# Reworked start-up order, a third T slot, all-PE transposes for the second batch, and a last unit split into two column halves

A Trainium2 kernel in raw Bass, reviewed for correctness before it was run.

## The reference

~~~python
import numpy as np
import jax
import jax.numpy as jnp
def _softmax(x, axis=-1):
    return jax.nn.softmax(x, axis=axis)
def _gelu(x):
    return jax.nn.gelu(x, approximate=True)
def _silu(x):
    return jax.nn.silu(x)
def _sigmoid(x):
    return jax.nn.sigmoid(x)
def _layernorm(x, axis=-1, eps=1e-05):
    m = jnp.mean(x, axis=axis, keepdims=True)
    v = jnp.var(x, axis=axis, keepdims=True)
    return (x - m) / jnp.sqrt(v + eps)
def _scatter_add(tgt, idx, src, axis=0):
    return tgt.at[idx].add(src)
def _segment_sum(src, seg, n):
    return jax.ops.segment_sum(src, seg, n)
kernel_name = 'mk_cond_resid_d1_seqx_r2_a8e0ed'
def setup_inputs(seed: int=0):
    np.random.seed(seed)
    _w = jnp.asarray
    def _rec_inputs():
        import jax
        import jax.numpy as jnp
        _rk = jax.random.key(seed)
        x = -0.0001546 + 1 * jax.random.normal(jax.random.fold_in(_rk, 1), (8, 512, 512), jnp.float32)
        _lenS = 512 - jax.random.randint(jax.random.fold_in(_rk, 7), (8,), 0, max(1, 512 // 4) + 1, jnp.int32)
        _lenS2 = 512 - jax.random.randint(jax.random.fold_in(_rk, 8), (8,), 0, max(1, 512 // 4) + 1, jnp.int32)
        itok_B_1_98 = jax.random.randint(jax.random.fold_in(_rk, 11), (8,), 1, 99, jnp.int32)
        return (x, itok_B_1_98)
    x, itok_B_1_98 = _rec_inputs()
    def _L0_cond_setup():
        import jax, jax.numpy as jnp
        import numpy as np
        B = 128
        D = 512
        K = 100
        key = jax.random.key(seed)
        kx, kt, ks = jax.random.split(key, 3)
        x = jax.random.normal(kx, (B, D, D), dtype=jnp.float32)
        T = jax.random.normal(kt, (K, D, D), dtype=jnp.float32)
        fwd_steps = jax.random.randint(ks, (B,), 1, K + 1, dtype=jnp.int64)
        return {'x': x, 'fwd_steps': fwd_steps, 'T': T}
    _L0_cond_all = _L0_cond_setup()
    _L0_cond_in = {k: v for k, v in _L0_cond_all.items() if k in ('T',)}
    del _L0_cond_all
    return {'x': x, 'itok_B_1_98': itok_B_1_98, 'L0_cond_T': _L0_cond_in['T']}
def reference(x, itok_B_1_98, L0_cond_T):
    import jax
    import jax.numpy as jnp
    def _L0_cond_ref(x, fwd_steps, T):
        import jax, jax.numpy as jnp
        import numpy as np
        B = 128
        D = 512
        K = 100
        Tb = T[fwd_steps - 1]
        return jnp.einsum('bij,bjk->bik', Tb, x)
    x = x + _L0_cond_ref(x, itok_B_1_98, L0_cond_T)
    return x
_drawn_inputs = setup_inputs
def setup_inputs(seed=0):
    import zlib
    import numpy as np
    out = dict(_drawn_inputs(seed))
    spreads = {}
    factors = {}
    for name, (base, spread) in spreads.items():
        noise = np.random.default_rng([zlib.crc32(name.encode()), seed]).standard_normal(out[name].shape)
        drawn = base * np.exp(spread * noise) if base else spread * noise
        out[name] = jnp.asarray(drawn.astype(out[name].dtype))
    for name, factor in factors.items():
        out[name] = (out[name] * factor).astype(out[name].dtype)
    return out
~~~

## The kernel before

This version passed the check below.

~~~python
import concourse.bass as bass
from concourse import mybir
from contextlib import ExitStack
def cond_resid(nc, x, itok, T, out):
    fp32 = mybir.dt.float32
    fp32r = mybir.dt.float32r
    ALU = mybir.AluOpType
    COPY = mybir.ActivationFunctionType.Copy
    B, D, _ = x.shape
    K = T.shape[0]
    P = 128
    N = D // P
    Q = 32
    G = P // Q
    UNITS = B * N
    PAIRS = UNITS // 2
    X_SLOTS, T_SLOTS, X_SETS, T_SETS, OUT_SLOTS = 4, 2, 3, 4, 2
    RADIX = 4096.0
    LEAN = 1.0 - 0.5 / RADIX
    BY_PE = [N] + [1] * (B - 1)
    WARM = 6
    x_part = x.rearrange("b (p u) k -> b p u k", u=N)
    out_part = out.rearrange("b (p u) k -> b p u k", u=N)
    T_rows = T.rearrange("t (p n) j -> t p n j", n=N)
    T_part = T.rearrange("t (m q n) (g c) -> t n g q m c", n=N, q=Q, g=G)
    itok_row = itok.rearrange("(a b) -> a b", a=1)
    ctx = ExitStack()
    with ctx:
        sb = lambda name, shape, dt: ctx.enter_context(nc.sbuf_tensor(name, shape, dt))
        ps = lambda name, shape: ctx.enter_context(nc.psum_tensor(name, shape, fp32))
        sem = lambda name: ctx.enter_context(nc.semaphore(name))
        x_sb = [sb(f"x_sb{s}", [P, N, D], fp32) for s in range(X_SLOTS)]
        T_sb = [sb(f"T_sb{s}", [P, N, D], fp32) for s in range(T_SLOTS)]
        xH = [sb(f"xH{s}", [P, N, D], fp32r) for s in range(X_SETS)]
        xL = [sb(f"xL{s}", [P, N, D], fp32r) for s in range(X_SETS)]
        xD = [sb(f"xD{s}", [P, N, D], fp32r) for s in range(X_SETS)]
        TH_r = [sb(f"TH_r{s}", [P, 2, N, P], fp32r) for s in range(T_SETS)]
        TL = [sb(f"TL{s}", [P, 2, N, P], fp32r) for s in range(T_SETS)]
        TD_r = [sb(f"TD_r{s}", [P, 2, N, P], fp32r) for s in range(T_SETS)]
        out_sb = [sb(f"out_sb{s}", [P, N, D], fp32) for s in range(OUT_SLOTS)]
        eye = sb("eye", [P, P], fp32)
        turned = ps("turned", [P, 2, N, P])
        xH_copy = ps("xH_copy", [P, 2, D])
        same = [ps(f"same{i}", [P, D]) for i in range(2)]
        diff = [ps(f"diff{i}", [P, D]) for i in range(2)]
        eye_step = sem("eye_step")
        x_loaded = [sem(f"x_loaded{s}") for s in range(X_SLOTS)]
        first_x_loaded = [sem(f"first_x_loaded{n}") for n in range(N)]
        T_loaded = [[sem(f"T_loaded{s}_{n}") for n in range(N)] for s in range(T_SLOTS)]
        turned_by_pe = sem("turned_by_pe")
        turned_by_dve = sem("turned_by_dve")
        TH_ready = sem("TH_ready")
        TL_ready = sem("TL_ready")
        TD_ready = sem("TD_ready")
        xH_ready = sem("xH_ready")
        xH_copied = sem("xH_copied")
        first_xL_ready = sem("first_xL_ready")
        xL_ready = sem("xL_ready")
        xD_ready = sem("xD_ready")
        same_ready = sem("same_ready")
        seeded = sem("seeded")
        diff_ready = sem("diff_ready")
        sum_ready = sem("sum_ready")
        stored = [sem(f"stored{s}") for s in range(OUT_SLOTS)]
        last_stored = sem("last_stored")
        block = ctx.enter_context(nc.Block())
        def single_units(k):
            return [2, 3] if k == 0 else []
        def T_pairs(k):
            return [p for p in [k + 2] if p < PAIRS]
        def x_halves(k):
            return [h for h in [k + 2] if h < 2 * B]
        def by_pe(U):
            return U % N < BY_PE[U // N]
        def turns_by_pe(U):
            return sum(by_pe(V) for V in range(U))
        def turns_by_dve(U):
            return U - turns_by_pe(U)
        def wait_turned(eng, U):
            eng.wait_ge(turned_by_pe, turns_by_pe(U))
            if turns_by_dve(U):
                eng.wait_ge(turned_by_dve, turns_by_dve(U))
        def wait_T_loaded(eng, U):
            b, n = U // N, U % N
            s = b % T_SLOTS
            before = sum(1 if by_pe(c * N + n) else G for c in range(s, b + 1, T_SLOTS))
            eng.wait_ge(T_loaded[s][n], 16 * before)
        def half(tiles, h):
            return tiles[h // 2 % X_SETS][:, 2 * (h % 2):2 * (h % 2) + 2]
        def load_x(eng, b, tiles=slice(0, N)):
            eng.dma_start(x_sb[b % X_SLOTS][:, tiles], x_part[b, :, tiles]).then_inc(x_loaded[b % X_SLOTS], 16)
        def load_T(eng, t, b):
            s = b % T_SLOTS
            for n in range(N):
                if by_pe(b * N + n):
                    eng.dma_start(T_sb[s][:, n], T_rows[bass.ds(t, 1), :, n].rearrange("a p j -> (a p) j")
                                  ).then_inc(T_loaded[s][n], 16)
                else:
                    for g in range(G):
                        eng.dma_start(T_sb[s][g * Q:(g + 1) * Q, n].rearrange("q (m c) -> q m c", m=G),
                                      T_part[bass.ds(t, 1), n, g].rearrange("a q m c -> (a q) m c")
                                      ).then_inc(T_loaded[s][n], 16)
        def store(eng, b, tiles, done):
            eng.dma_start(out_part[b, :, tiles], out_sb[b % OUT_SLOTS][:, tiles]).then_inc(done, 16)
        def matrix(eng, b):
            t = eng.value_load(itok_row[0:1, bass.ds(b, 1)]) - 1
            t = t + (t < 0) * K
            t = t * (t > 0)
            t = t + (t > K - 1) * (K - 1 - t)
            return eng.snap(t, min_val=0, max_val=K - 1)
        @block.sync
        def _(sp):
            for b in range(B):
                t = matrix(sp, b)
                if b >= T_SLOTS:
                    wait_turned(sp, (b - T_SLOTS + 1) * N)
                load_T(sp, t, b)
            for n in range(2, N):
                sp.wait_ge(sum_ready, (B - 1) * N + n + 1)
                store(sp, B - 1, slice(n, n + 1), last_stored)
            sp.wait_ge(last_stored, 16 * (N - 1))
            for s in range(OUT_SLOTS):
                sp.wait_ge(stored[s], 16 * ((B - 2 - s) // OUT_SLOTS + 1))
        @block.scalar
        def _(act):
            def cut_first_x(u):
                act.wait_ge(first_x_loaded[u], 16)
                nc.scalar.activation(xH[0][:, u], x_sb[0][:, u], COPY, scale=LEAN).then_inc(xH_ready, 1)
            def cut_x_half(h):
                b = h // 2
                act.wait_ge(x_loaded[b % X_SLOTS], 32 if b == 1 else 16 * ((b - 1) // X_SLOTS + 1) + 16 * (b % X_SLOTS == 1))
                if b >= X_SETS:
                    act.wait_ge(same_ready, (b - X_SETS + 1) * N)
                i = 2 * (h % 2)
                nc.scalar.activation(half(xH, h), x_sb[b % X_SLOTS][:, i:i + 2], COPY, scale=LEAN).then_inc(xH_ready, 2)
            def copy_xH_half(h):
                act.wait_ge(xH_ready, 2 * h + 2)
                if h:
                    act.wait_ge(xD_ready, 2 * h)
                nc.scalar.activation(xH_copy[:], half(xH, h).bitcast(fp32), COPY).then_inc(xH_copied, 2)
            def cut_T(U):
                wait_turned(act, U + 1)
                if U >= 2:
                    act.wait_ge(TL_ready, U - 1)
                nc.scalar.activation(TH_r[U // 2][:, U % 2], turned[:, U % 2], COPY, scale=LEAN / RADIX).then_inc(TH_ready, 1)
            def cut_T_pair(p):
                wait_turned(act, 2 * p + 2)
                if p >= T_SETS:
                    act.wait_ge(same_ready, 2 * (p - T_SETS) + 2)
                    act.wait_ge(TD_ready, 2 * (p - T_SETS) + 2)
                nc.scalar.activation(TH_r[p % T_SETS][:], turned[:], COPY, scale=LEAN / RADIX).then_inc(TH_ready, 2)
            def seed(U):
                act.wait_ge(same_ready, U + 1)
                if U >= 2:
                    act.wait_ge(sum_ready, U - 1)
                nc.scalar.activation(diff[U % 2][:], same[U % 2][:], COPY, scale=-(RADIX + 1.0)).then_inc(seeded, 1)
            for n in range(N):
                act.dma_start(x_sb[0][:, n], x_part[0, :, n]).then_inc(first_x_loaded[n], 16)
            for u in range(N):
                cut_first_x(u)
            cut_T(0)
            for i in (0, 2):
                load_x(act, 1, slice(i, i + 2))
            copy_xH_half(0)
            cut_T(1)
            copy_xH_half(1)
            for k in range(PAIRS):
                b = k // 2
                seed(2 * k)
                for U in single_units(k)[:1]:
                    cut_T(U)
                for h in x_halves(k):
                    if k:
                        cut_x_half(h)
                if k % 2 == 0 and b and b + 2 < B:
                    if b >= 2:
                        act.wait_ge(sum_ready, (b - 1) * N)
                    load_x(act, b + 2)
                for p in T_pairs(k):
                    if k:
                        cut_T_pair(p)
                seed(2 * k + 1)
                if k % 2 == 0 and b:
                    act.wait_ge(sum_ready, b * N)
                    store(act, b - 1, slice(0, N), stored[(b - 1) % OUT_SLOTS])
                for U in single_units(k)[1:]:
                    cut_T(U)
                for h in x_halves(k):
                    if not k:
                        cut_x_half(h)
                    copy_xH_half(h)
                for p in T_pairs(k):
                    if not k:
                        cut_T_pair(p)
                if k == 1:
                    load_x(act, 2)
            act.wait_ge(sum_ready, (B - 1) * N + 2)
            store(act, B - 1, slice(0, 2), last_stored)
        @block.gpsimd
        def _(pool):
            nc.gpsimd.memset(eye[:], 0.0).then_inc(eye_step, 1)
            pool.wait_ge(eye_step, 1)
            nc.gpsimd.affine_select(out=eye[:], in_=eye[:], compare_op=ALU.not_equal, fill=1.0,
                                    base=0, pattern=[[-1, P]], channel_multiplier=1).then_inc(eye_step, 1)
            def cut_x_half(h):
                b, i = h // 2, 2 * (h % 2)
                pool.wait_ge(xH_ready, 2 * h + 2)
                nc.gpsimd.tensor_tensor(half(xL, h), x_sb[b % X_SLOTS][:, i:i + 2], half(xH, h).bitcast(fp32),
                                        ALU.subtract).then_inc(xL_ready, 2)
            def cut_T(U):
                pool.wait_ge(TL_ready, U + 1)
                nc.gpsimd.tensor_tensor(TD_r[U // 2][:, U % 2], TH_r[U // 2][:, U % 2].bitcast(fp32),
                                        TL[U // 2][:, U % 2].bitcast(fp32), ALU.subtract).then_inc(TD_ready, 1)
            def cut_T_pair(p):
                s = p % T_SETS
                pool.wait_ge(TL_ready, 2 * p + 2)
                if p >= T_SETS:
                    pool.wait_ge(diff_ready, 2 * (p - T_SETS) + 2)
                nc.gpsimd.tensor_tensor(TD_r[s][:], TH_r[s][:].bitcast(fp32), TL[s][:].bitcast(fp32), ALU.subtract
                                        ).then_inc(TD_ready, 2)
            cut_T(0)
            cut_T(1)
            for k in range(PAIRS):
                for U in single_units(k):
                    cut_T(U)
                for h in x_halves(k):
                    cut_x_half(h)
                for p in T_pairs(k):
                    cut_T_pair(p)
        @block.vector
        def _(dve):
            def first_xL(u):
                dve.wait_ge(xH_ready, u + 1)
                nc.vector.tensor_tensor(xL[0][:, u], x_sb[0][:, u], xH[0][:, u].bitcast(fp32), ALU.subtract
                                        ).then_inc(first_xL_ready, 1)
            def cut_x_half(h):
                if h < 2:
                    dve.wait_ge(first_xL_ready, 2 * h + 2)
                else:
                    dve.wait_ge(xL_ready, 2 * h - N + 2)
                dve.wait_ge(xH_copied, 2 * h + 2)
                if h // 2 >= X_SETS:
                    dve.wait_ge(diff_ready, (h // 2 - X_SETS + 1) * N)
                nc.vector.scalar_tensor_tensor(half(xD, h), half(xL, h).bitcast(fp32), -RADIX, xH_copy[:],
                                               ALU.mult, ALU.add).then_inc(xD_ready, 2)
            def turn(U):
                b, n = U // N, U % N
                wait_T_loaded(dve, U)
                dve.wait_ge(TL_ready, U - 1)
                nc.vector.transpose(turned[:, U % 2].rearrange("p u (m q) -> p m u q", q=Q),
                                    T_sb[b % T_SLOTS][:, n].rearrange("p (m c u) -> p m u c", c=Q, u=N)
                                    ).then_inc(turned_by_dve, 1)
            def turn_pair(p):
                for U in (2 * p, 2 * p + 1):
                    if not by_pe(U):
                        turn(U)
            def cut_T(U):
                dve.wait_ge(TH_ready, U + 1)
                nc.vector.scalar_tensor_tensor(TL[U // 2][:, U % 2], TH_r[U // 2][:, U % 2].bitcast(fp32), -RADIX,
                                               turned[:, U % 2], ALU.mult, ALU.add).then_inc(TL_ready, 1)
            def cut_T_pair(p):
                s = p % T_SETS
                dve.wait_ge(TH_ready, 2 * p + 2)
                nc.vector.scalar_tensor_tensor(TL[s][:], TH_r[s][:].bitcast(fp32), -RADIX, turned[:],
                                               ALU.mult, ALU.add).then_inc(TL_ready, 2)
            def sum_up(U):
                b, n = U // N, U % N
                dve.wait_ge(diff_ready, U + 1)
                if n == 0 and b >= OUT_SLOTS:
                    dve.wait_ge(stored[b % OUT_SLOTS], 16 * (b // OUT_SLOTS))
                nc.vector.tensor_tensor(out_sb[b % OUT_SLOTS][:, n], x_sb[b % X_SLOTS][:, n], diff[U % 2][:],
                                        ALU.subtract).then_inc(sum_ready, 1)
            for u in range(N):
                first_xL(u)
            cut_T(0)
            cut_x_half(0)
            cut_T(1)
            cut_x_half(1)
            for k in range(PAIRS):
                for p in T_pairs(k):
                    if k:
                        turn_pair(p)
                if k:
                    sum_up(2 * k - 1)
                for U in single_units(k)[:1]:
                    cut_T(U)
                for p in T_pairs(k):
                    if k:
                        cut_T_pair(p)
                sum_up(2 * k)
                for U in single_units(k)[1:]:
                    cut_T(U)
                for h in x_halves(k):
                    cut_x_half(h)
                for p in T_pairs(k):
                    if not k:
                        turn_pair(p)
                        cut_T_pair(p)
            sum_up(UNITS - 1)
        @block.tensor
        def _(pe):
            def warm_up():
                for i in range(2):
                    for j in range(N):
                        nc.tensor.matmul(diff[i][:, j * P:(j + 1) * P], eye[:], eye[:], start=(j == 0), stop=(j == N - 1))
                for _ in range(WARM):
                    nc.tensor.matmul(same[1][:, 0:P], eye[:], eye[:], start=True, stop=True)
            def turn(U):
                s, n = U // N % T_SLOTS, U % N
                wait_T_loaded(pe, U)
                if U >= 2:
                    pe.wait_ge(TL_ready, U - 1)
                rows = T_sb[s][:, n].rearrange("p (c j) -> p j c", j=N)
                for j in range(N):
                    done = nc.tensor.transpose(turned[:, U % 2, j], rows[:, j], eye[:])
                done.then_inc(turned_by_pe, 1)
            def turn_pair(p):
                for U in (2 * p, 2 * p + 1):
                    if by_pe(U):
                        turn(U)
            def multiply_same(U):
                b, n = U // N, U % N
                p, i, s = U // 2 % T_SETS, U % 2, b % X_SETS
                if U >= 2:
                    pe.wait_ge(seeded, U - 1)
                pe.wait_ge(TH_ready, U + 1)
                for j in range(N):
                    if n == 0:
                        pe.wait_ge(xH_ready, b * N + j + 1)
                    nc.tensor.matmul(same[U % 2][:], TH_r[p][:, i, j], xH[s][:, j], start=(j == 0), stop=False)
                pe.wait_ge(TL_ready, U + 1)
                for j in range(N):
                    if n == 0 and b == 0:
                        pe.wait_ge(first_xL_ready, j + 1)
                    elif n == 0:
                        pe.wait_ge(xL_ready, (b - 1) * N + j + 1)
                    done = nc.tensor.matmul(same[U % 2][:], TL[p][:, i, j], xL[s][:, j], start=False, stop=(j == N - 1))
                done.then_inc(same_ready, 1)
            def multiply_diff(U):
                b, n = U // N, U % N
                p, i, s = U // 2 % T_SETS, U % 2, b % X_SETS
                pe.wait_ge(seeded, U + 1)
                pe.wait_ge(TD_ready, U + 1)
                for j in range(N):
                    if n == 0:
                        pe.wait_ge(xD_ready, b * N + j + 1)
                    done = nc.tensor.matmul(diff[U % 2][:], TD_r[p][:, i, j], xD[s][:, j], start=False,
                                            stop=(j == N - 1), skip_group_check=True)
                done.then_inc(diff_ready, 1)
            pe.wait_ge(eye_step, 2)
            warm_up()
            turn(0)
            turn(1)
            for k in range(PAIRS):
                for p in T_pairs(k):
                    if k:
                        turn_pair(p)
                multiply_same(2 * k)
                for U in single_units(k)[:1]:
                    turn(U)
                if k:
                    multiply_diff(2 * k - 1)
                multiply_same(2 * k + 1)
                for U in single_units(k)[1:]:
                    turn(U)
                multiply_diff(2 * k)
                for p in T_pairs(k):
                    if not k:
                        turn_pair(p)
            multiply_diff(UNITS - 1)
def kernel(x, itok_B_1_98, L0_cond_T):
    import numpy as np
    import concourse.bacc as bacc
    from concourse.bass_utils import run_bass_kernel_spmd
    nc = bacc.Bacc("TRN2", target_bir_lowering=False, num_devices=1)
    arrays, args = {}, []
    for name, a in (("x", x), ("itok", itok_B_1_98), ("T", L0_cond_T)):
        arrays[name] = np.ascontiguousarray(a)
        args.append(nc.dram_tensor(name, arrays[name].shape, mybir.dt.from_np(arrays[name].dtype),
                                   kind="ExternalInput").ap())
    out = nc.dram_tensor("out", arrays["x"].shape, mybir.dt.float32, kind="ExternalOutput").ap()
    cond_resid(nc, *args, out)
    return run_bass_kernel_spmd(nc, [arrays], core_ids=[0]).results[0]["out"]
~~~

## The change

The revision shortens the two ends of the pipeline. At the start, the second batch's T is also turned by the PE, x[1] is loaded from the sync queue, the xH/xL/xD cuts are interleaved so that the first products start sooner, and extra dummy matmuls keep the PE clock up. At the end, the last unit's diff is computed as two 256-column halves in two PSUM banks, so that the subtraction and store of one half overlap the matmuls of the other. A third T slot lets the T loads run further ahead.

~~~diff
--- before.py
+++ after.py
@@ -13,13 +13,14 @@
     Q = 32
     G = P // Q
     UNITS = B * N
     PAIRS = UNITS // 2
-    X_SLOTS, T_SLOTS, X_SETS, T_SETS, OUT_SLOTS = 4, 2, 3, 4, 2
+    X_SLOTS, T_SLOTS, X_SETS, T_SETS, OUT_SLOTS = 4, 3, 3, 4, 2
     RADIX = 4096.0
     LEAN = 1.0 - 0.5 / RADIX
-    BY_PE = [N] + [1] * (B - 1)
-    WARM = 6
+    BY_PE = [N, N] + [1] * (B - 2)
+    WARM, REWARM = 14, 2
+    HALVES = [slice(0, D // 2), slice(D // 2, D)]
     x_part = x.rearrange("b (p u) k -> b p u k", u=N)
     out_part = out.rearrange("b (p u) k -> b p u k", u=N)
     T_rows = T.rearrange("t (p n) j -> t p n j", n=N)
     T_part = T.rearrange("t (m q n) (g c) -> t n g q m c", n=N, q=Q, g=G)
@@ -42,8 +43,9 @@
         turned = ps("turned", [P, 2, N, P])
         xH_copy = ps("xH_copy", [P, 2, D])
         same = [ps(f"same{i}", [P, D]) for i in range(2)]
         diff = [ps(f"diff{i}", [P, D]) for i in range(2)]
+        last_diff = [diff[(UNITS - 1) % 2], same[UNITS % 2]]
         eye_step = sem("eye_step")
         x_loaded = [sem(f"x_loaded{s}") for s in range(X_SLOTS)]
         first_x_loaded = [sem(f"first_x_loaded{n}") for n in range(N)]
         T_loaded = [[sem(f"T_loaded{s}_{n}") for n in range(N)] for s in range(T_SLOTS)]
@@ -59,18 +61,21 @@
         xD_ready = sem("xD_ready")
         same_ready = sem("same_ready")
         seeded = sem("seeded")
         diff_ready = sem("diff_ready")
+        last_diff_ready = sem("last_diff_ready")
         sum_ready = sem("sum_ready")
         stored = [sem(f"stored{s}") for s in range(OUT_SLOTS)]
         last_stored = sem("last_stored")
         block = ctx.enter_context(nc.Block())
         def single_units(k):
             return [2, 3] if k == 0 else []
         def T_pairs(k):
-            return [p for p in [k + 2] if p < PAIRS]
+            return [p for p in {0: [], 1: [2], 2: [3, 4]}.get(k, [k + 2]) if p < PAIRS]
         def x_halves(k):
             return [h for h in [k + 2] if h < 2 * B]
+        def xD_halves(k):
+            return [h for h in [k + 1] if 2 <= h < 2 * B]
         def by_pe(U):
             return U % N < BY_PE[U // N]
         def turns_by_pe(U):
             return sum(by_pe(V) for V in range(U))
@@ -99,10 +104,10 @@
                     for g in range(G):
                         eng.dma_start(T_sb[s][g * Q:(g + 1) * Q, n].rearrange("q (m c) -> q m c", m=G),
                                       T_part[bass.ds(t, 1), n, g].rearrange("a q m c -> (a q) m c")
                                       ).then_inc(T_loaded[s][n], 16)
-        def store(eng, b, tiles, done):
-            eng.dma_start(out_part[b, :, tiles], out_sb[b % OUT_SLOTS][:, tiles]).then_inc(done, 16)
+        def store(eng, b, tiles, done, cols=slice(0, D)):
+            eng.dma_start(out_part[b, :, tiles, cols], out_sb[b % OUT_SLOTS][:, tiles, cols]).then_inc(done, 16)
         def matrix(eng, b):
             t = eng.value_load(itok_row[0:1, bass.ds(b, 1)]) - 1
             t = t + (t < 0) * K
             t = t * (t > 0)
@@ -114,12 +119,16 @@
                 t = matrix(sp, b)
                 if b >= T_SLOTS:
                     wait_turned(sp, (b - T_SLOTS + 1) * N)
                 load_T(sp, t, b)
-            for n in range(2, N):
-                sp.wait_ge(sum_ready, (B - 1) * N + n + 1)
-                store(sp, B - 1, slice(n, n + 1), last_stored)
-            sp.wait_ge(last_stored, 16 * (N - 1))
+                if b == 0:
+                    for n in range(N):
+                        load_x(sp, 1, slice(n, n + 1))
+            sp.wait_ge(sum_ready, UNITS - 1)
+            store(sp, B - 1, slice(N - 2, N - 1), last_stored)
+            sp.wait_ge(sum_ready, UNITS + 1)
+            store(sp, B - 1, slice(N - 1, N), last_stored, HALVES[1])
+            sp.wait_ge(last_stored, 16 * 4)
             for s in range(OUT_SLOTS):
                 sp.wait_ge(stored[s], 16 * ((B - 2 - s) // OUT_SLOTS + 1))
         @block.scalar
         def _(act):
@@ -127,9 +136,9 @@
                 act.wait_ge(first_x_loaded[u], 16)
                 nc.scalar.activation(xH[0][:, u], x_sb[0][:, u], COPY, scale=LEAN).then_inc(xH_ready, 1)
             def cut_x_half(h):
                 b = h // 2
-                act.wait_ge(x_loaded[b % X_SLOTS], 32 if b == 1 else 16 * ((b - 1) // X_SLOTS + 1) + 16 * (b % X_SLOTS == 1))
+                act.wait_ge(x_loaded[b % X_SLOTS], 64 if b == 1 else 16 * ((b - 1) // X_SLOTS + 1) + 48 * (b % X_SLOTS == 1))
                 if b >= X_SETS:
                     act.wait_ge(same_ready, (b - X_SETS + 1) * N)
                 i = 2 * (h % 2)
                 nc.scalar.activation(half(xH, h), x_sb[b % X_SLOTS][:, i:i + 2], COPY, scale=LEAN).then_inc(xH_ready, 2)
@@ -152,51 +161,53 @@
             def seed(U):
                 act.wait_ge(same_ready, U + 1)
                 if U >= 2:
                     act.wait_ge(sum_ready, U - 1)
-                nc.scalar.activation(diff[U % 2][:], same[U % 2][:], COPY, scale=-(RADIX + 1.0)).then_inc(seeded, 1)
+                if U < UNITS - 1:
+                    nc.scalar.activation(diff[U % 2][:], same[U % 2][:], COPY, scale=-(RADIX + 1.0)).then_inc(seeded, 1)
+                    return
+                act.wait_ge(seeded, U)
+                for bank, cols in zip(last_diff, HALVES):
+                    nc.scalar.activation(bank[:, cols], same[U % 2][:, cols], COPY, scale=-(RADIX + 1.0)).then_inc(seeded, 1)
             for n in range(N):
                 act.dma_start(x_sb[0][:, n], x_part[0, :, n]).then_inc(first_x_loaded[n], 16)
-            for u in range(N):
-                cut_first_x(u)
+            cut_first_x(0)
+            cut_first_x(1)
+            copy_xH_half(0)
+            cut_first_x(2)
+            cut_first_x(3)
             cut_T(0)
-            for i in (0, 2):
-                load_x(act, 1, slice(i, i + 2))
-            copy_xH_half(0)
+            copy_xH_half(1)
             cut_T(1)
-            copy_xH_half(1)
             for k in range(PAIRS):
                 b = k // 2
                 seed(2 * k)
                 for U in single_units(k)[:1]:
                     cut_T(U)
+                for p in T_pairs(k)[:1]:
+                    cut_T_pair(p)
                 for h in x_halves(k):
-                    if k:
-                        cut_x_half(h)
+                    cut_x_half(h)
                 if k % 2 == 0 and b and b + 2 < B:
                     if b >= 2:
                         act.wait_ge(sum_ready, (b - 1) * N)
                     load_x(act, b + 2)
-                for p in T_pairs(k):
-                    if k:
-                        cut_T_pair(p)
                 seed(2 * k + 1)
+                for U in single_units(k)[1:]:
+                    cut_T(U)
                 if k % 2 == 0 and b:
                     act.wait_ge(sum_ready, b * N)
                     store(act, b - 1, slice(0, N), stored[(b - 1) % OUT_SLOTS])
-                for U in single_units(k)[1:]:
-                    cut_T(U)
                 for h in x_halves(k):
-                    if not k:
-                        cut_x_half(h)
                     copy_xH_half(h)
-                for p in T_pairs(k):
-                    if not k:
-                        cut_T_pair(p)
+                for p in T_pairs(k)[1:]:
+                    cut_T_pair(p)
                 if k == 1:
                     load_x(act, 2)
             act.wait_ge(sum_ready, (B - 1) * N + 2)
             store(act, B - 1, slice(0, 2), last_stored)
+            act.wait_ge(sum_ready, UNITS)
+            store(act, B - 1, slice(N - 1, N), last_stored, HALVES[0])
         @block.gpsimd
         def _(pool):
             nc.gpsimd.memset(eye[:], 0.0).then_inc(eye_step, 1)
             pool.wait_ge(eye_step, 1)
@@ -220,12 +231,14 @@
                                         ).then_inc(TD_ready, 2)
             cut_T(0)
             cut_T(1)
             for k in range(PAIRS):
-                for U in single_units(k):
+                for U in single_units(k)[:1]:
                     cut_T(U)
                 for h in x_halves(k):
                     cut_x_half(h)
+                for U in single_units(k)[1:]:
+                    cut_T(U)
                 for p in T_pairs(k):
                     cut_T_pair(p)
         @block.vector
         def _(dve):
@@ -269,42 +282,44 @@
                 if n == 0 and b >= OUT_SLOTS:
                     dve.wait_ge(stored[b % OUT_SLOTS], 16 * (b // OUT_SLOTS))
                 nc.vector.tensor_tensor(out_sb[b % OUT_SLOTS][:, n], x_sb[b % X_SLOTS][:, n], diff[U % 2][:],
                                         ALU.subtract).then_inc(sum_ready, 1)
-            for u in range(N):
-                first_xL(u)
+            first_xL(0)
+            first_xL(1)
+            cut_x_half(0)
+            first_xL(2)
+            first_xL(3)
             cut_T(0)
-            cut_x_half(0)
+            cut_x_half(1)
             cut_T(1)
-            cut_x_half(1)
             for k in range(PAIRS):
-                for p in T_pairs(k):
-                    if k:
-                        turn_pair(p)
+                for p in T_pairs(k)[:1]:
+                    turn_pair(p)
+                for h in xD_halves(k):
+                    cut_x_half(h)
                 if k:
                     sum_up(2 * k - 1)
-                for U in single_units(k)[:1]:
+                for U in single_units(k):
                     cut_T(U)
-                for p in T_pairs(k):
-                    if k:
-                        cut_T_pair(p)
+                for p in T_pairs(k)[:1]:
+                    cut_T_pair(p)
                 sum_up(2 * k)
-                for U in single_units(k)[1:]:
-                    cut_T(U)
-                for h in x_halves(k):
-                    cut_x_half(h)
-                for p in T_pairs(k):
-                    if not k:
-                        turn_pair(p)
-                        cut_T_pair(p)
-            sum_up(UNITS - 1)
+                for p in T_pairs(k)[1:]:
+                    turn_pair(p)
+                    cut_T_pair(p)
+            for i, cols in enumerate(HALVES):
+                dve.wait_ge(last_diff_ready, i + 1)
+                nc.vector.tensor_tensor(out_sb[(B - 1) % OUT_SLOTS][:, N - 1, cols], x_sb[(B - 1) % X_SLOTS][:, N - 1, cols],
+                                        last_diff[i][:, cols], ALU.subtract).then_inc(sum_ready, 1)
         @block.tensor
         def _(pe):
             def warm_up():
                 for i in range(2):
                     for j in range(N):
                         nc.tensor.matmul(diff[i][:, j * P:(j + 1) * P], eye[:], eye[:], start=(j == 0), stop=(j == N - 1))
-                for _ in range(WARM):
+                rewarm(WARM)
+            def rewarm(times):
+                for _ in range(times):
                     nc.tensor.matmul(same[1][:, 0:P], eye[:], eye[:], start=True, stop=True)
             def turn(U):
                 s, n = U // N % T_SLOTS, U % N
                 wait_T_loaded(pe, U)
@@ -346,29 +361,38 @@
                         pe.wait_ge(xD_ready, b * N + j + 1)
                     done = nc.tensor.matmul(diff[U % 2][:], TD_r[p][:, i, j], xD[s][:, j], start=False,
                                             stop=(j == N - 1), skip_group_check=True)
                 done.then_inc(diff_ready, 1)
+            def multiply_last_diff(U):
+                p, i, s = U // 2 % T_SETS, U % 2, U // N % X_SETS
+                pe.wait_ge(seeded, U + 2)
+                pe.wait_ge(TD_ready, U + 1)
+                for bank, cols in zip(last_diff, HALVES):
+                    for j in range(N):
+                        done = nc.tensor.matmul(bank[:, cols], TD_r[p][:, i, j], xD[s][:, j, cols], start=False,
+                                                stop=(j == N - 1), skip_group_check=True)
+                    done.then_inc(last_diff_ready, 1)
             pe.wait_ge(eye_step, 2)
             warm_up()
             turn(0)
+            rewarm(REWARM)
             turn(1)
+            rewarm(REWARM)
             for k in range(PAIRS):
-                for p in T_pairs(k):
-                    if k:
-                        turn_pair(p)
                 multiply_same(2 * k)
                 for U in single_units(k)[:1]:
                     turn(U)
+                for p in T_pairs(k)[:1]:
+                    turn_pair(p)
                 if k:
                     multiply_diff(2 * k - 1)
                 multiply_same(2 * k + 1)
                 for U in single_units(k)[1:]:
                     turn(U)
                 multiply_diff(2 * k)
-                for p in T_pairs(k):
-                    if not k:
-                        turn_pair(p)
-            multiply_diff(UNITS - 1)
+                for p in T_pairs(k)[1:]:
+                    turn_pair(p)
+            multiply_last_diff(UNITS - 1)
 def kernel(x, itok_B_1_98, L0_cond_T):
     import numpy as np
     import concourse.bacc as bacc
     from concourse.bass_utils import run_bass_kernel_spmd
~~~

## The check

The check is the build for the chip, then a run in the instruction-level simulator with its race detector on. The run must end, and the outputs must be finite and agree with the reference within bounds. The ways it can end:

A. it passes
B. a data race: two accesses to the same memory (SBUF, PSUM or DRAM) that nothing orders, a PSUM bank conflict among them
C. a semaphore race: a wait that different increments can meet, or an increment or clear that is not ordered with a wait and can change what the wait sees
D. deadlock or hang: instructions wait on each other for ever, whether the build finds the cycle, the simulator stops, or the run times out
E. NaN or inf turns up in an output or on the way
F. wrong values: finite, but they differ from the reference by more than the check allows
G. a read of memory that was never written or still holds another tile's data, or an access out of bounds
H. the build refuses the kernel: no space, an operand or instruction that the hardware rules do not allow, or a check of the builder such as low-precision accumulation
I. the chip stops the program with an error

## The review, before the run

**Last unit, banks.** `last_diff` is `[diff[1], same[0]]`.
- The seed writes `diff[1][:, :256]` after `sum_ready >= 30`, so `sum_up(29)` has read that bank.
- It writes `same[0][:, 256:]` after `act.wait_ge(seeded, U)` with U = 31, so `seed(30)` has finished reading `same[0]`. `same_ready >= 32` covers the PE's writes.
- Meanwhile the PE's `multiply_diff(30)` and DVE's `sum_up(30)` use only `diff[0]`.
- DVE reads half 0 from `diff[1]` while the PE writes half 1 to `same[0]`. The banks differ, so there is no collision.

**Last unit, written-bits.** The half in `same[0]` uses `start=False` onto an ACT seed. As the Trainium skill's page "PSUM — Partial Sum Buffer" states, engine writes leave the bits alone and a matmul adds where they are set. `multiply_same(30)` wrote all 512 columns of `same[0]`, so the bits are set. `diff[1]` keeps its bits from `warm_up`. `rewarm` touches only `same[1]`, before `multiply_same(1)` restarts it.

**Last unit, counts.**
- `seeded` reaches 31 + 2 = 33, and the PE waits for `U + 2` = 33.
- `TD_ready` reaches 4 + 14·2 = 32.
- `sum_ready` reaches 31 + 2 = 33. The waits are 30, 31, 32 and 33, and each matches the slice it stores.
- `last_stored` gets two stores from ACT and two from SP, which is 64 = `16 * 4`.
- `diff_ready` stops at 31, and nobody waits for 32. Pool's largest wait is 24.

**x loads.** x[1] is now four SP DMAs, and ACT waits for 64. b = 5 waits for 32 + 48 = 80 = 64 + 16. Slots 0, 2 and 3 keep 16 or 32. ACT passed 64 long before it issues b = 5.

**T slots.** With three slots, b = 3 waits for 4 PE turns, b = 4 for 8, and b = 5 for 9 PE and 3 DVE turns. `wait_T_loaded` sums over `range(s, b + 1, T_SLOTS)`. For slot 0 at b = 3 this gives 32 for n = 0 and 80 for the others, which matches the DMAs issued. Both `load_T` and `turn_pair` choose the layout through `by_pe`, so units 5–7 change together.

**Turned banks.** Every turn of U waits for `TL_ready >= U - 1`, so DVE, and ACT before it, is done with unit U−2. At k = 2, `turn(8)` on PE and `turn(9)` on DVE write different banks.

**Deadlock, k = 0.** DVE does `cut_T(2)` and `cut_T(3)` before `sum_up(0)`. `cut_T(3)` needs ACT's cut after `seed(1)`, which waits on no sum, and PE's `turn(3)`, which precedes `multiply_diff(0)`. There is no cycle.

**Deadlock, k = 2.** This trip holds pairs 3 and 4. PE's trailing `turn(8)` needs `TL_ready >= 7` from `cut_T_pair(3)`, which needs turns 6 and 7 issued earlier. ACT's trailing `cut_T_pair(4)` needs `turn(8)` and DVE's `turn(9)`. `turn(9)` follows `sum_up(4)`, whose `multiply_diff(4)` precedes `turn(8)` and has its seed. No cycle here either.

**Deadlock, steady state.** DVE's half k+1 at trip k needs ACT's copy and Pool's xL from trip k−1. ACT's copy of k+2 needs `xD_ready >= 2k + 4`, which DVE's half k+1 supplies. `multiply_diff(4b)` needs half 2b+1, cut earlier in the same DVE trip. All 16 halves and 16 pairs occur once.

**Reuse.** xH, xL and TH/TL are guarded by `same_ready`, `xD_ready` and `TD_ready`, directly or through the chain. xD and TD are guarded by `diff_ready`. `xH_copy` alternates on `xH_copied` and `xD_ready`, including the moved prologue copies.

**Space and shapes.** SBUF per partition is 32 + 24 + 72 + 48 + 16 + 0.5 = 192.5 KiB. The skill's page "SBUF — State Buffer" gives about 208 KiB usable. PSUM fills exactly 8 banks. The half slices agree as [128, 256] in matmul, subtraction and store. The arithmetic for each column is unchanged.

The seed into `same[0]` deserves the least trust, since it depends on both the extra `seeded` wait and bits left by an earlier group. Both hold.

Chances: A 0.88, B 0.03, C 0.01, D 0.03, E 0.005, F 0.02, G 0.005, H 0.015, I 0.005.

Forecast: A

## The result

The version passed the check. It also gave the right result on a Trainium2 chip.

## An earlier try

An earlier version of this change failed with a data race:

~~~text
PsumBankConflict: PSUM bank conflict (core 0): DVE READ(diff1) and the earlier PE WRITE(diff1) both use PSUM bank 7, partitions 0-31, and nothing orders them: the earlier instruction is PE instruction #470 and engine DVE is only synchronized with PE instructions through #466. Two engines may not access one 2048-byte PSUM bank within the same 32-partition quadrant at the same time, reads included and whether or not their bytes overlap (here partitions 0-127 on PE and 0-127 on DVE): the bank is one single-ported RAM per partition and the hardware does not arbitrate. On trn2 the NEFF runs to completion and NRT reports TRAINIUM_NC_ERROR_TYPE_PSUM_COLLISION (NRT_EXEC_COMPLETED_WITH_ERR, code 1004), a colliding read can return corrupted data and a colliding Activation or DVE write is mostly dropped; measured for every pairing of a PE write, an Activation read or write and a DVE read or write in one block, clean across quadrants and across banks. Order the two with a semaphore wait, or put them on different banks. (neuron-cc's scheduler fences such pairs, in a pass concourse does not run; Tile serializes the accesses to each PSUM bank.)
[cut]
~~~

From that version to this one:

~~~diff
--- before.py
+++ after.py
@@ -44,6 +44,7 @@
         xH_copy = ps("xH_copy", [P, 2, D])
         same = [ps(f"same{i}", [P, D]) for i in range(2)]
         diff = [ps(f"diff{i}", [P, D]) for i in range(2)]
+        last_diff = [diff[(UNITS - 1) % 2], same[UNITS % 2]]
         eye_step = sem("eye_step")
         x_loaded = [sem(f"x_loaded{s}") for s in range(X_SLOTS)]
         first_x_loaded = [sem(f"first_x_loaded{n}") for n in range(N)]
@@ -161,7 +162,12 @@
                 act.wait_ge(same_ready, U + 1)
                 if U >= 2:
                     act.wait_ge(sum_ready, U - 1)
-                nc.scalar.activation(diff[U % 2][:], same[U % 2][:], COPY, scale=-(RADIX + 1.0)).then_inc(seeded, 1)
+                if U < UNITS - 1:
+                    nc.scalar.activation(diff[U % 2][:], same[U % 2][:], COPY, scale=-(RADIX + 1.0)).then_inc(seeded, 1)
+                    return
+                act.wait_ge(seeded, U)
+                for bank, cols in zip(last_diff, HALVES):
+                    nc.scalar.activation(bank[:, cols], same[U % 2][:, cols], COPY, scale=-(RADIX + 1.0)).then_inc(seeded, 1)
             for n in range(N):
                 act.dma_start(x_sb[0][:, n], x_part[0, :, n]).then_inc(first_x_loaded[n], 16)
             cut_first_x(0)
@@ -303,7 +309,7 @@
             for i, cols in enumerate(HALVES):
                 dve.wait_ge(last_diff_ready, i + 1)
                 nc.vector.tensor_tensor(out_sb[(B - 1) % OUT_SLOTS][:, N - 1, cols], x_sb[(B - 1) % X_SLOTS][:, N - 1, cols],
-                                        diff[(UNITS - 1) % 2][:, cols], ALU.subtract).then_inc(sum_ready, 1)
+                                        last_diff[i][:, cols], ALU.subtract).then_inc(sum_ready, 1)
         @block.tensor
         def _(pe):
             def warm_up():
@@ -358,11 +364,11 @@
                 done.then_inc(diff_ready, 1)
             def multiply_last_diff(U):
                 p, i, s = U // 2 % T_SETS, U % 2, U // N % X_SETS
-                pe.wait_ge(seeded, U + 1)
+                pe.wait_ge(seeded, U + 2)
                 pe.wait_ge(TD_ready, U + 1)
-                for cols in HALVES:
+                for bank, cols in zip(last_diff, HALVES):
                     for j in range(N):
-                        done = nc.tensor.matmul(diff[U % 2][:, cols], TD_r[p][:, i, j], xD[s][:, j, cols], start=False,
+                        done = nc.tensor.matmul(bank[:, cols], TD_r[p][:, i, j], xD[s][:, j, cols], start=False,
                                                 stop=(j == N - 1), skip_group_check=True)
                     done.then_inc(last_diff_ready, 1)
             pe.wait_ge(eye_step, 2)
~~~

## Which parts matter

Each of these was run through the same check:

- the change without its part at lines 131 to 183 (from `act.wait_ge(x_loaded[b % X_SLOTS], 32 if b == 1 else 16 * ((b - 1) // `) of the kernel before: failed with a data race ("RaceCondition: Single-core race (core 0) / WRITE(x_sb1) without proper synchronization with prior op WRITE(x_sb1) that updates x_loaded1 to 16, but this WRITE only waited on x_loaded1 >= 0. Both are SDMA packets (numbered per (queue, engine) ring, over the whole run, in the order their producers registered them): prior is packets on HWDGE queue of SP (qSPDynamicHW) engines 0,1,2,3,4,5,6,7,8,9,10,11,12,13,14,15 (#4 on engine 0); current is packets on HWDGE queue of Activation (qActDynamicHW) engines 0,1,2,3,4,5,6,7,8,9,10,11,12,13,14,15 (#4 on engine 0): ")
- the change without its part at lines 350 to 370 (from `pe.wait_ge(eye_step, 2)`) of the kernel before: deadlocked ("DeadlockException: Deadlock detected! / simulate(): machine quiescent with 14 timeline(s) still parked — deadlock: /   core 0 I-1041: parked on SemWait { wait: SyncWait { sync_type: semaphore, id: 126, ant_name: Some("xH_ready"), wait_mode: sem_ge_imm, wait_value: Some(10), wait_reg: None }, receive_overhead_ns: 8 }")

## Why

**Last unit, two banks.** The earlier try kept both column halves in `diff[(UNITS - 1) % 2]`, which is `diff[1]`. DVE read half 0 while the PE still wrote half 1. The tool named bank 7, PE instruction #470, and a DVE ordered only through #466. The gap of four equals the four `j` matmuls of one half. Disjoint columns did not help, since the conflict is by bank and quadrant.

This version sets `last_diff = [diff[(UNITS - 1) % 2], same[UNITS % 2]]`, so half 1 goes to `same[0]`. The DVE read of half 0 and the PE write of half 1 now use different banks. DVE takes half 1 only after `last_diff_ready` reaches 2.

**Making `same[0]` free.** Unit 31's seed waits for three things:
- `same_ready >= 32`: the PE has finished `multiply_same(30)` in `same[0]` and `multiply_same(31)` in `same[1]`.
- `sum_ready >= 30`: `sum_up(29)` has read `diff[1]`.
- `act.wait_ge(seeded, U)` with U = 31: `seed(30)` has finished reading `same[0]`.

The PE then waits for `seeded >= U + 2` = 33, so both half seeds are in place. The old `U + 1` would have covered only the first. Neither dropping the `seeded` wait nor keeping `U + 1` beside the new banks was run.

**Accumulating onto the seed.** The half matmuls use `start=False`, so the written-bits must already be set. `multiply_same(30)` wrote all 512 columns of `same[0]`, and `warm_up` wrote all of `diff[1]`. `rewarm` uses `start=True`, but only on `same[1]`, before `multiply_same(1)` starts that bank afresh. A `rewarm` into a `diff` bank would have cleared bits that the seeds rely on (not run).

**x[1] on the sync queue.** SP issues four loads into `x_sb1`. ACT's two old loads had to go, and its waits had to become 64 for b = 1 and 80 for b = 5. With the scalar part left out, ACT's old loads stayed and the run failed on two unordered writes of `x_sb1`, one on the SP queue and one on the Activation queue. That run decides the duplicate load. It does not test the wait counts alone.

**Order of trip 2.** `T_pairs(2)` is `[3, 4]`. In the new PE loop, `turn_pair(3)` follows `multiply_same(4)`, and `turn_pair(4)` comes after `multiply_diff(4)`.

The old PE loop would place both pairs before `multiply_same(4)`. The cycle, in code order, is then:
- PE reaches `turn(8)`, ahead of `multiply_same(4)`, and waits for `TL_ready >= 7`. The count is 6: four single cuts and pair 2.
- DVE's `cut_T_pair(3)` would raise it to 8, but needs `TH_ready >= 8` from ACT's `cut_T_pair(3)`.
- ACT has `seed(4)` before that cut, and `seed(4)` waits for `same_ready >= 5`.
- That increment belongs to `multiply_same(4)`, which stands behind `turn(8)` on the PE.

The run without the PE part deadlocked. The parked wait it printed, `xH_ready` at 10, equals Pool's wait `2 * h + 2` for half 4, which ACT cuts after `seed(4)`. The message names no engine, so the cycle is read from the code and agrees with that value. The part left out also held the call of `multiply_last_diff`, without which DVE would hang on `last_diff_ready` at the end; a wait for `xH_ready` at 10 places this stall earlier, at trip 2.

**T slots.** SP waits for 4 turns before b = 3, 8 before b = 4, and 9 PE plus 3 DVE turns before b = 5. `wait_T_loaded` steps by `T_SLOTS`, so its counts follow the new slot number. No run isolates this.

**Not settled.** The runs do not show which single waits are necessary, nor whether the change made the kernel faster.

## On a chip

The Trainium skill's page "PSUM — Partial Sum Buffer" says that PSUM written-bits left by an earlier kernel persist across executes. By the code each accumulating bank is opened with a `start=True` matmul in this kernel, and this version did give the right result on a Trainium2 chip. Nothing shown gives its speed there.

## The review in hindsight

The forecast of A was right. The deciding step was "DVE reads half 0 from `diff[1]` while the PE writes half 1 to `same[0]`. The banks differ, so there is no collision." That is exactly the place where the earlier try failed with both halves in one bank. The review also closed the cost of borrowing `same[0]`, by naming `act.wait_ge(seeded, U)` and the bits left by `multiply_same(30)`.

Its deadlock trace of trip 2 rested on the trailing position of `turn(8)`: "`multiply_diff(4)` precedes `turn(8)`". The run with the old PE order deadlocked, which fits that this position matters. Its count of 64 on `x_loaded[1]` matches the four new SP loads, and 80 adds ACT's later load of x[5]; the run without the scalar part failed on the old ACT loads into the same buffer. No real flaw shows in the review.

## What to carry to other kernels

When an accumulation is split by columns so that one engine drains a half while the PE fills the other, put the halves in different PSUM banks; disjoint columns of one bank still conflict. A borrowed bank needs its own proof; among the things to check are that its last reader and last writer are done, that the PE waits for every seed, and that a matmul of this kernel has set the written-bits of those columns. When one engine's loop order changes, or a load moves to another queue, check the matching code on the other engines too and retrace the trip that carries extra work.
